# A change to a kernel

A Trainium2 kernel in raw Bass. Each change is traced through the code before it is run; then its result is given, and at the end why.

## The inputs

The reference program's inputs, by name, type and shape:

~~~text
x: float32 [32, 128, 128]
itok_B_0_2: int32 [32]
itok_B_0_7: int32 [32]
fside_BxSxS_0: float32 [32, 128, 128]
itok_B_0_5: int32 [32]
L0_cond_W1: float32 [128, 32]
L0_cond_b1: float32 [32]
L0_cond_v: float32 [32]
L1_cond_weight: float32 [8, 128, 128]
L1_cond_bias: float32 [8, 128]
L2_cond_wi: float32 [5, 128, 512]
L2_cond_wo: float32 [5, 512, 128]
L2_cond_swi: float32 [2, 128, 512]
L2_cond_swo: float32 [2, 512, 128]
L2_cond_g1: float32 [384, 128]
L2_cond_g2: float32 [128, 3]
L3_cond_braak_embed: float32 [6, 128]
~~~

## The kernel

This version passes the check below. Parts that the changes do not touch are left out, as marked.

~~~python
from contextlib import ExitStack
import concourse.bass as bass
from concourse import mybir
F32 = mybir.dt.float32
F32R = mybir.dt.float32r
BF16 = mybir.dt.bfloat16
I32 = mybir.dt.int32
ALU = mybir.AluOpType
ACT = mybir.ActivationFunctionType
AX = mybir.AxisListType.X
GS = 4
NEG = -1e30
# ... lines 13 to 15 left out
        self.first = isinstance(number, int) and number == 0
        self.fresh = isinstance(turn, int) and turn == 0
def fixed(n):
    return Group(n, n % 2, n // 2)
def looped(i, off):
    return Group(i * 2 + off, off % 2, i + off // 2)
def build(nc, x, tok_mask, tok_subj, side, tok_stage, w1, b1, v, subj_w, subj_b, wi, wo, swi, swo, g1, g2, embed, out):
    B, S, D = x.shape
    A = w1.shape[1]
    NSUB = subj_w.shape[0]
    NEXP, _, F = wi.shape
    NSTAGE = embed.shape[0]
    NSH = swi.shape[0]
    FC = F // 128
    NG = B // GS
    EX = 1 + NSH
    CH = EX * FC
# ... lines 33 to 35 left out
    with ExitStack() as ctx:
        def sb(name, shape, dt=F32):
            return ctx.enter_context(nc.sbuf_tensor(name, shape, dt))
        def sem(name):
            return ctx.enter_context(nc.semaphore(name))
        def sems(name, n=2):
            return [sem(f"{name}{i}") for i in range(n)]
        ident = sb("ident", [128, 128])
        identb = sb("identb", [128, 128], BF16)
        ones = sb("ones", [128, 128])
        masks = sb("masks", [128, NEXP, S], BF16)
        toks = sb("toks", [1, 3, B], I32)
        tokb = sb("tokb", [128, 2, B], I32)
# ... lines 49 to 52 left out
        is1 = sb("is1", [128, B])
        up = sb("up", [128, 1])
        down = sb("down", [128, 1])
        cnt = sb("cnt", [128, B])
        onehot = sb("onehot", [NSUB, B])
# ... lines 58 to 65 stand in the diff
        swi_in = sb("swi_in", [128, NSH, F])
        swi_h = sb("swi_h", [128, NSH, F], F32R)
        swi_l = sb("swi_l", [128, NSH, F], F32R)
        swo_in = sb("swo_in", [128, NSH, FC, D])
        swo_h = sb("swo_h", [128, NSH, FC, D], F32R)
        swo_l = sb("swo_l", [128, NSH, FC, D], F32R)
        g1_sb = sb("g1_sb", [128, EX, D])
        g2_sb = sb("g2_sb", [128, EX])
        x_in = [sb(f"x_in{p}", [128, GS, D]) for p in range(2)]
        mask_in = [sb(f"mask_in{p}", [128, GS, S], BF16) for p in range(2)]
        wsub = [sb(f"wsub{p}", [128, GS, D]) for p in range(2)]
        wi_in = [sb(f"wi_in{p}", [128, GS, F]) for p in range(2)]
        wo_in = [sb(f"wo_in{p}", [128, GS, FC, D]) for p in range(2)]
        side_in = [sb(f"side_in{p}", [128, GS, D]) for p in range(2)]
        emb_in = [sb(f"emb_in{p}", [128, GS, S]) for p in range(2)]
        x2t = [sb(f"x2t{p}", [128, GS, S]) for p in range(2)]
        x2h = [sb(f"x2h{p}", [128, N], F32R) for p in range(2)]
        x2l = [sb(f"x2l{p}", [128, N], F32R) for p in range(2)]
        out_sb = sb("out_sb", [128, B, D])
        xt = sb("xt", [128, GS, S])
        th = sb("th", [128, S])
        nmax1 = sb("nmax1", [128, GS])
# ... lines 88 to 90 left out
        p1 = sb("p1", [128, GS, S])
        pn = sb("pn", [128, GS, S])
        pnt = sb("pnt", [128, GS, S])
        x1t = sb("x1t", [128, GS, S])
# ... lines 95 to 97 left out
        eo = sb("eo", [128, EX, GS, S])
# ... lines 99 to 104 left out
        gw = sb("gw", [128, GS, EX])
        x3t = sb("x3t", [128, GS, S])
        kt = sb("kt", [128, GS, S])
        qt = sb("qt", [128, GS, S])
        x3n = sb("x3n", [128, GS, D])
        nmax2 = sb("nmax2", [128, GS])
        sum2 = sb("sum2", [128, GS])
        rec2 = sb("rec2", [128, GS])
        p2 = sb("p2", [128, GS, S])
        p2t = sb("p2t", [128, GS, S])
        def bank(name):
            return ctx.enter_context(nc.psum_tensor(name, [128, GS, S], F32))
        fb = bank("fb")
        kb = bank("kb")
# ... lines 119 to 132 stand in the diff
            sem(n) for n in ("xt_ps", "xt_sb", "z_ps", "th_sb", "sc_ps", "nmax1_sb", "p1_sb", "den1_sb", "rec1_sb",
                             "pn_sb"))
        pnt_ps, pnt_sb, x1_ps, x1_sb, x2_ps, x2_sb, x2h_sb, x2l_sb = (
            sem(n) for n in ("pnt_ps", "pnt_sb", "x1_ps", "x1_sb", "x2_ps", "x2_sb", "x2h_sb", "x2l_sb"))
        h_ps, h_sb, hl_sb, hid_used, eo_sb = (sem(n) for n in ("h_ps", "h_sb", "hl_sb", "hid_used", "eo_sb"))
        g1_ps, gprod_sb, g2_ps, gnmax_sb, gsh_sb, gexp_sb, gsum_sb, grec_sb, gw_sb, x3_sb = (
            sem(n) for n in ("g1_ps", "gprod_sb", "g2_ps", "gnmax_sb", "gsh_sb", "gexp_sb", "gsum_sb", "grec_sb",
                             "gw_sb", "x3_sb"))
        kt_ps, kt_sb, qt_sb, x3n_ps, x3n_sb, at_ps, nmax2_sb, p2_sb, rec2_sb, p2t_ps, p2t_sb, pv_ps, out_rdy = (
            sem(n) for n in ("kt_ps", "kt_sb", "qt_sb", "x3n_ps", "x3n_sb", "at_ps", "nmax2_sb", "p2_sb", "rec2_sb",
                             "p2t_ps", "p2t_sb", "pv_ps", "out_rdy"))
        def flat(t):
# ... lines 145 to 150 stand in the diff
            with eng.Fori(0, (NG - 2 - peeled) // 2) as i:
                for u in range(2):
                    step(looped(i, u), looped(i, u + 1), looped(i, u + 2))
            for g in range(NG - 1 - peeled, NG - 1):
                step(fixed(g - 1), fixed(g), fixed(g + 1))
            step(fixed(NG - 2), fixed(NG - 1), None)
            back(fixed(NG - 1))
        block = ctx.enter_context(nc.Block())
        @block.sync
        def _(sp):
# ... lines 161 to 175 stand in the diff
                    sp.wait_ge(hid_used, CH * (g.n - 2) + FC)
                for b in range(GS):
                    sp.dma_start(wi_in[g.p][:, b, :],
                                 wi[bass.ds(kinds[b], 1)].rearrange("o d f -> d (o f)")).then_inc(ld_wi[g.p], 16)
# ... lines 180 to 182 left out
            def load_back(g):
                stages = picks(g, 2, NSTAGE)
                if not g.fresh or not isinstance(g.n, int):
                    sp.wait_ge(h_ps, CH * g.n + 1)
                sp.dma_start(side_in[g.p][:],
                             side[bass.ds(g.n * GS, GS)].rearrange("b s d -> s b d")).then_inc(ld_side[g.p], 16)
# ... lines 189 to 219 stand in the diff
                load_back(gm)
# ... lines 221 to 229 stand in the diff
            nc.gpsimd.memset(masks[:], 0.0).then_inc(pool_set, 1)
            nc.gpsimd.iota(row_i[:], pattern=[[0, 1]], base=0, channel_multiplier=1).then_inc(pool_set, 1)
            nc.gpsimd.memset(ones[:], 1.0).then_inc(pool_set, 1)
            pool.wait_ge(pool_set, 4)
            nc.gpsimd.affine_select(out=ident[:], in_=ident[:], compare_op=ALU.not_equal, fill=1.0, base=0,
                                    pattern=[[-1, 128]], channel_multiplier=1).then_inc(ident_set, 1)
            nc.gpsimd.affine_select(out=masks[:, 0, :], in_=masks[:, 0, :], compare_op=ALU.is_ge, fill=NEG, base=0,
                                    pattern=[[-1, S]], channel_multiplier=1).then_inc(masks_set, 1)
            nc.gpsimd.affine_select(out=masks[:, 1, :], in_=masks[:, 1, :], compare_op=ALU.is_ge, fill=NEG, base=0,
                                    pattern=[[1, S]], channel_multiplier=-1).then_inc(masks_set, 1)
# ... lines 240 to 287 stand in the diff
                    act.wait_ge(h_ps, CH * (g.n - 1))
                nc.scalar.activation(x2h[g.p][:], flat(x2t[g.p]), ACT.Identity).then_inc(x2h_sb, 1)
            def hidden(g, c):
                act.wait_ge(h_ps, CH * g.n + c + 1)
# ... lines 292 to 300 left out
            def gate(g):
                act.wait_ge(gsh_sb, g.n + 1)
                nc.scalar.activation(gexp[:], gsh[:], ACT.Exp).then_inc(gexp_sb, 1)
            def copy_kt(g):
# ... lines 305 to 330 stand in the diff
                for c in range(CH):
                    hidden(gm, c)
# ... lines 333 to 383 stand in the diff
                                        ALU.is_equal).then_inc(onehot_set, 1)
                nc.vector.tensor_scalar(is0[:], tokf[:, 0, :], 0.0, None, ALU.is_equal).then_inc(cnt_set, 1)
                nc.vector.tensor_scalar(is1[:], tokf[:, 0, :], 1.0, None, ALU.is_equal).then_inc(cnt_set, 1)
                nc.vector.tensor_scalar(up[:], row[:], 1.0, float(2 - S), ALU.mult, ALU.add).then_inc(cnt_set, 1)
                nc.vector.tensor_scalar(down[:], row[:], -1.0, 1.0, ALU.mult, ALU.add).then_inc(cnt_set, 1)
                dve.wait_ge(cnt_set, 4)
                nc.vector.tensor_scalar(cnt[:], is0[:], up[:, 0:1], float(S - 1), ALU.mult, ALU.add).then_inc(cnt_set, 1)
# ... lines 391 to 396 stand in the diff
                    nc.vector.tensor_tensor(subj_t[:, half, :], hb[n][:],
                                            ident[:].rearrange("p (o s) -> p o s", o=1).to_broadcast([128, GS, S]),
                                            ALU.add).then_inc(subj_set, 1)
                dve.wait_ge(bias_ps, 1)
# ... lines 401 to 407 stand in the diff
                dve.wait_ge(den1_sb, g.n + 1)
                nc.vector.reciprocal(rec1[:], den1[:]).then_inc(rec1_sb, 1)
                dve.wait_ge(rec1_sb, g.n + 1)
                for b in range(GS):
                    nc.vector.scalar_tensor_tensor(out=pn[:, b, :], in0=p1[:, b, :], scalar=rec1[:, b:b + 1],
                                                   in1=ident[:], op0=ALU.mult, op1=ALU.add).then_inc(pn_sb, 1)
            def add_bias(g):
# ... lines 415 to 421 stand in the diff
                dve.wait_ge(h_sb, CH * g.n + c + 1)
                nc.vector.scalar_tensor_tensor(out=h_lo[c % NH][:], in0=flat(hb[c % NH]), scalar=0.0,
                                               in1=h_hi[c % NH][:].bitcast(F32), op0=ALU.max,
# ... lines 425 to 431 left out
            def gate2(g):
                dve.wait_ge(g2_ps, g.n + 1)
                logits = gb[:, 1, 0:GS * EX].rearrange("p (b e) -> p b e", e=EX)
                nc.vector.tensor_reduce(gnmax[:], logits, AX, ALU.max, negate=True).then_inc(gnmax_sb, 1)
# ... lines 436 to 442 stand in the diff
                nc.vector.reciprocal(grec[:], gsum[:]).then_inc(grec_sb, 1)
                dve.wait_ge(grec_sb, g.n + 1)
# ... lines 445 to 477 stand in the diff
                for c in range(CH):
# ... lines 479 to 556 stand in the diff
                cols = slice(k * 128, (k + 1) * 128)
                dst = hb[c % NH]
                if c >= NH or not g.first:
                    pe.wait_ge(h_sb, CH * g.n + c + 1 - NH)
# ... lines 561 to 580 left out
            def outp(g, c):
# ... lines 582 to 592 left out
                else:
# ... lines 594 to 597 left out
                    nc.tensor.matmul(flat(acc), swo_h[:, e - 1, k, :], hh, start=k == 0, stop=False)
                    nc.tensor.matmul(flat(acc), swo_l[:, e - 1, k, :], hh, start=False, stop=False)
                    m = nc.tensor.matmul(flat(acc), swo_h[:, e - 1, k, :], hl, start=False, stop=k == FC - 1)
                m.then_inc(hid_used, 1)
            def gate1(g):
                pe.wait_ge(eo_sb, EX * (g.n + 1))
                if g.first:
                    pe.wait_ge(ld_gate, 32)
                    pe.wait_ge(bias_set, 1)
                for e in range(EX):
                    m = nc.tensor.matmul(gb[:, 0, 0:GS], g1_sb[:, e, :], eo[:, e, :, 0], start=e == 0, stop=e == EX - 1)
                m.then_inc(g1_ps, 1)
            def gate2(g):
                pe.wait_ge(gprod_sb, g.n + 1)
                nc.tensor.matmul(gb[:, 1, 0:GS * EX], ones[:], gprod[:].rearrange("p b e -> p (b e)"),
                                 start=True, stop=True).then_inc(g2_ps, 1)
            def key_turn(g):
                pe.wait_ge(ld_side[g.p], 16 * (g.turn + 1))
# ... lines 616 to 678 stand in the diff
                            z(gf)
                        if c == 2:
                            scores1(gf)
                        if c == 5:
                            pn_turn(gf)
                        if c == 6:
                            pooled(gf)
# ... lines 686 to 698 stand in the diff
        "L2_cond_g2", "L3_cond_braak_embed"]
def kernel(**inputs):
    import concourse.bacc as bacc
# ... lines 702 to 712 left out
~~~

## The check

Each version is built for the chip and then run in the instruction-level simulator with its race detector on. The run must end, and the outputs must be finite and agree with the reference within bounds. A version can fail by a data race, a semaphore race, a deadlock, NaN or inf, wrong values, a read of memory that it has not written, or a refusal by the build. The simulator fills memory that was never written with NaN and refuses most reads of bytes that still belong to an earlier tile. The race detector takes semaphore waits and drains, with what follows from them, as order. Queue order serves between TensorE's matmuls and transposes, except in the row-tile case below; on another engine it does not order a compute instruction's write after an earlier compute instruction's read, whatever the distance. It also counts as data races, when nothing orders them, two engines on one PSUM bank and 32-partition quadrant, reads included; two matmuls from different row tiles of one tiling mode into one bank and quadrant; and two Pool instructions in which different Q7 cores both read or both write the same 16 partitions, the cores being counted from each operand's start partition. A wait on an engine's compute instruction covers its earlier compute instructions. Most reads of SBUF or PSUM bytes last written under another tensor's name are refused, padding included.

## Change 1, to the kernel above

~~~diff
--- before.py
+++ after.py
@@ -58,8 +58,10 @@
         bias_rows = sb("bias_rows", [NSUB, D])
         bias = sb("bias", [128, B])
         w1p = sb("w1p", [128, GS, 128])
-        b1c = sb("b1c", [128, 1])
-        vcol = sb("vcol", [128, 1])
+        w1_in = sb("w1_in", [128, A])
+        rows_in = sb("rows_in", [1, 2, A])
+        rows_rep = sb("rows_rep", [1, 2, GS, A])
+        cols = sb("cols", [128, 2])
         vp = sb("vp", [128, GS, 128])
         subj_in = sb("subj_in", [128, NSUB, D])
         subj_t = sb("subj_t", [128, NSUB, D])
@@ -119,14 +121,16 @@
         gb = bank("gb")
         hb = [bank(f"hb{i}") for i in range(NH)]
         ab = [bank(f"ab{i}") for i in range(2)]
-        ld_tok, ld_w1, ld_subj, ld_small, ld_swi, ld_swo, ld_gate = (
-            sem(n) for n in ("ld_tok", "ld_w1", "ld_subj", "ld_small", "ld_swi", "ld_swo", "ld_gate"))
+        ld_tok, ld_tokb, ld_w1, ld_rows, ld_subj, ld_bias, ld_swi, ld_swo, ld_gate = (
+            sem(n) for n in ("ld_tok", "ld_tokb", "ld_w1", "ld_rows", "ld_subj", "ld_bias", "ld_swi", "ld_swo",
+                             "ld_gate"))
         ld_x, ld_mask, ld_wsub, ld_wi, ld_wo, ld_side, ld_emb = (
             sems(n) for n in ("ld_x", "ld_mask", "ld_wsub", "ld_wi", "ld_wo", "ld_side", "ld_emb"))
         st_out = sem("st_out")
-        pool_set, masks_set, ident_set, tok_set, cnt_set, w1p_zero, vp_zero, vp_set, onehot_set = (
-            sem(n) for n in ("pool_set", "masks_set", "ident_set", "tok_set", "cnt_set", "w1p_zero", "vp_zero",
-                             "vp_set", "onehot_set"))
+        pool_set, masks_set, ident_set, tok_set, cnt_set, pads_zero, w1p_set, rows_set, cols_ps, cols_set, vp_set = (
+            sem(n) for n in ("pool_set", "masks_set", "ident_set", "tok_set", "cnt_set", "pads_zero", "w1p_set",
+                             "rows_set", "cols_ps", "cols_set", "vp_set"))
+        onehot_set = sem("onehot_set")
         bias_ps, bias_set, subj_ps, subj_set, sw_hi, sw_lo = (
             sem(n) for n in ("bias_ps", "bias_set", "subj_ps", "subj_set", "sw_hi", "sw_lo"))
         xt_ps, xt_sb, z_ps, th_sb, sc_ps, nmax1_sb, p1_sb, den1_sb, rec1_sb, pn_sb = (
@@ -145,6 +149,15 @@
             return t[:].rearrange("p b s -> p (b s)")
         def acc_of(g, e):
             return ab[(EX * g.p + e) % 2]
+        ALL = slice(0, GS)
+        def one(b):
+            return slice(b, b + 1)
+        def count(samples):
+            return samples.stop - samples.start
+        def front_bank(g):
+            return kb if isinstance(g.n, int) and g.n == 1 else fb
+        def back_bank(g, b):
+            return (fb, hb[0], hb[1], hb[2])[b] if isinstance(g.n, int) and g.n == NG - 1 else kb
         def pipeline(eng, front, step, back, peeled=0):
             front(fixed(0))
             step(None, fixed(0), fixed(1))
@@ -161,15 +174,20 @@
             def picks(g, row, count):
                 return [sp.value_load(toks[0:1, row, bass.ds(g.n * GS + b, 1)], min_val=0, max_val=count - 1)
                         for b in range(GS)]
+            def load_x(g):
+                sp.dma_start(x_in[g.p][:], x[bass.ds(g.n * GS, GS)].rearrange("b s d -> s b d")).then_inc(ld_x[g.p], 16)
+            def load_mask(g, kinds):
+                for b in range(GS):
+                    sp.dma_start(mask_in[g.p][:, b, :], masks[:, bass.ds(kinds[b], 1), :]).then_inc(ld_mask[g.p], 16)
+            def load_wsub(g, subjs):
+                for b in range(GS):
+                    sp.dma_start(wsub[g.p][:, b, :], subj_t[:, bass.ds(subjs[b], 1), :]).then_inc(ld_wsub[g.p], 16)
             def load_front(g):
                 kinds, subjs = picks(g, 0, NEXP), picks(g, 1, NSUB)
-                if not g.fresh:
-                    sp.wait_ge(x2_ps, g.n - 1)
-                sp.dma_start(x_in[g.p][:], x[bass.ds(g.n * GS, GS)].rearrange("b s d -> s b d")).then_inc(ld_x[g.p], 16)
-                for b in range(GS):
-                    sp.dma_start(mask_in[g.p][:, b, :], masks[:, bass.ds(kinds[b], 1), :]).then_inc(ld_mask[g.p], 16)
-                for b in range(GS):
-                    sp.dma_start(wsub[g.p][:, b, :], subj_t[:, bass.ds(subjs[b], 1), :]).then_inc(ld_wsub[g.p], 16)
+                sp.wait_ge(x2_ps, g.n - 1)
+                load_x(g)
+                load_mask(g, kinds)
+                load_wsub(g, subjs)
             def load_mid(g):
                 kinds = picks(g, 0, NEXP)
                 if not g.fresh:
@@ -189,31 +207,26 @@
                 for b in range(GS):
                     sp.dma_start(emb_in[g.p][:, b, :],
                                  embed[bass.ds(stages[b], 1)].to_broadcast([128, S])).then_inc(ld_emb[g.p], 16)
-            def store(g):
-                sp.wait_ge(out_rdy, GS * (g.n + 1))
-                sp.dma_start(out[bass.ds(g.n * GS, GS)].rearrange("b s d -> s b d"), out_sb[:, bass.ds(g.n * GS, GS), :]).then_inc(st_out, 16)
+            def store(g, b, count):
+                sp.dma_start(out[bass.ds(g.n * GS + b, count)].rearrange("b s d -> s b d"),
+                             out_sb[:, bass.ds(g.n * GS + b, count), :]).then_inc(st_out, 16)
             def front(g):
-                sp.dma_start(x_in[0][:], x[0:GS].rearrange("b s d -> s b d")).then_inc(ld_x[0], 16)
+                load_x(g)
                 for n, t in enumerate((tok_mask, tok_subj, tok_stage)):
                     sp.dma_start(toks[:, n, :], t.rearrange("(a b) -> a b", a=1)).then_inc(ld_tok, 16)
+                sp.dma_start(subj_in[:], subj_w.rearrange("s o h -> o s h")).then_inc(ld_subj, 16)
                 for n, t in enumerate((tok_mask, tok_subj)):
-                    sp.dma_start(tokb[:, n, :], t.rearrange("(a b) -> a b", a=1).to_broadcast([128, B])).then_inc(ld_tok, 16)
-                sp.dma_start(subj_in[:], subj_w.rearrange("s o h -> o s h")).then_inc(ld_subj, 16)
-                sp.wait_ge(ld_tok, 80)
+                    sp.dma_start(tokb[:, n, :], t.rearrange("(a b) -> a b", a=1).to_broadcast([128, B])).then_inc(ld_tokb, 16)
+                sp.wait_ge(ld_tok, 48)
+                kinds, subjs = picks(g, 0, NEXP), picks(g, 1, NSUB)
+                sp.wait_ge(masks_set, 3)
+                load_mask(g, kinds)
+                load_x(fixed(1))
+                load_mask(fixed(1), picks(fixed(1), 0, NEXP))
+                sp.wait_ge(subj_set, 2)
+                load_wsub(g, subjs)
                 load_mid(g)
-                sp.wait_ge(masks_set, 3)
-                for b in range(GS):
-                    kind = sp.value_load(toks[0:1, 0, b:b + 1], min_val=0, max_val=NEXP - 1)
-                    sp.dma_start(mask_in[0][:, b, :], masks[:, bass.ds(kind, 1), :]).then_inc(ld_mask[0], 16)
-                sp.wait_ge(subj_set, 2)
-                for b in range(GS):
-                    subj = sp.value_load(toks[0:1, 1, b:b + 1], min_val=0, max_val=NSUB - 1)
-                    sp.dma_start(wsub[0][:, b, :], subj_t[:, bass.ds(subj, 1), :]).then_inc(ld_wsub[0], 16)
-                sp.dma_start(swi_in[:], swi.rearrange("e d f -> d e f")).then_inc(ld_swi, 16)
-                sp.dma_start(swo_in[:], swo.rearrange("e (c f) d -> f e c d", c=FC)).then_inc(ld_swo, 16)
-                sp.dma_start(g1_sb[:], g1.rearrange("(c k) d -> k c d", c=EX)).then_inc(ld_gate, 16)
-                sp.dma_start(g2_sb[:], g2).then_inc(ld_gate, 16)
-                load_front(fixed(1))
+                load_wsub(fixed(1), picks(fixed(1), 1, NSUB))
             def step(gb_, gm, gf):
                 if gf is not None:
                     load_mid(gf)
@@ -221,9 +234,14 @@
                 if gf is not None and not (isinstance(gf.n, int) and gf.n == NG - 1):
                     load_front(Group(gf.n + 1, 1 - gf.p, gf.turn + gf.p))
                 if gb_ is not None:
-                    store(gb_)
-            pipeline(sp, front, step, store, peeled=2)
-            sp.wait_ge(st_out, 16 * NG)
+                    sp.wait_ge(out_rdy, GS * (gb_.n + 1))
+                    store(gb_, 0, GS)
+            def back(g):
+                for b in range(GS):
+                    sp.wait_ge(out_rdy, GS * g.n + b + 1)
+                    store(g, b, 1)
+            pipeline(sp, front, step, back, peeled=2)
+            sp.wait_ge(st_out, 16 * (NG - 1 + GS))
         @block.gpsimd
         def _(pool):
             nc.gpsimd.memset(ident[:], 0.0).then_inc(pool_set, 1)
@@ -240,48 +258,56 @@
             nc.gpsimd.affine_select(out=masks[:, 2:NEXP, :], in_=masks[:, 2:NEXP, :], compare_op=ALU.not_equal,
                                     fill=NEG, base=0, pattern=[[0, NEXP - 2], [-1, S]],
                                     channel_multiplier=1).then_inc(masks_set, 1)
+            pool.dma_start(bias_rows[:], subj_b).then_inc(ld_bias, 16)
+            pool.dma_start(swi_in[:], swi.rearrange("e d f -> d e f")).then_inc(ld_swi, 16)
+            pool.dma_start(swo_in[:], swo.rearrange("e (c f) d -> f e c d", c=FC)).then_inc(ld_swo, 16)
+            pool.dma_start(g1_sb[:], g1.rearrange("(c k) d -> k c d", c=EX)).then_inc(ld_gate, 16)
+            pool.dma_start(g2_sb[:], g2).then_inc(ld_gate, 16)
             def split_x2(g):
                 pool.wait_ge(x2h_sb, g.n + 1)
                 if not g.fresh:
                     pool.wait_ge(h_ps, CH * (g.n - 1))
                 nc.gpsimd.tensor_tensor(x2l[g.p][:], flat(x2t[g.p]), x2h[g.p][:].bitcast(F32),
                                         ALU.subtract).then_inc(x2l_sb, 1)
-            def query(g):
-                pool.wait_ge(x3_sb, EX * GS * (g.n + 1))
+            def query(g, samples=ALL):
+                pool.wait_ge(x3_sb, EX * (GS * g.n + samples.stop))
                 pool.wait_ge(ld_emb[g.p], 16 * GS * (g.turn + 1))
-                nc.gpsimd.tensor_tensor(qt[:], x3t[:], emb_in[g.p][:], ALU.add).then_inc(qt_sb, 1)
+                nc.gpsimd.tensor_tensor(qt[:, samples, :], x3t[:, samples, :], emb_in[g.p][:, samples, :],
+                                        ALU.add).then_inc(qt_sb, count(samples))
             def step(gb_, gm, gf):
                 if gb_ is not None:
                     query(gb_)
-                if gf is not None:
+                if gf is not None and not gf.fresh:
                     split_x2(gf)
-            pipeline(pool, split_x2, step, query)
+            def front(g):
+                split_x2(g)
+                split_x2(fixed(1))
+            def back(g):
+                for b in range(GS):
+                    query(g, one(b))
+            pipeline(pool, front, step, back)
         @block.scalar
         def _(act):
-            act.dma_start(bias_rows[:], subj_b).then_inc(ld_small, 16)
-            for b in range(GS):
-                act.dma_start(b1c[b * A:(b + 1) * A, :], b1.rearrange("(a o) -> a o", o=1)).then_inc(ld_small, 16)
-                act.dma_start(vcol[b * A:(b + 1) * A, :], v.rearrange("(a o) -> a o", o=1)).then_inc(ld_small, 16)
-            act.wait_ge(w1p_zero, 1)
-            for b in range(GS):
-                act.dma_start(w1p[:, b, b * A:(b + 1) * A], w1).then_inc(ld_w1, 16)
+            act.dma_start(w1_in[:], w1).then_inc(ld_w1, 16)
+            for n, t in enumerate((b1, v)):
+                act.dma_start(rows_in[:, n, :], t.rearrange("(o a) -> o a", o=1)).then_inc(ld_rows, 16)
             def copy_xt(g):
                 act.wait_ge(xt_ps, g.n + 1)
-                nc.scalar.copy(flat(xt), flat(fb)).then_inc(xt_sb, 1)
+                nc.scalar.copy(flat(xt), flat(front_bank(g))).then_inc(xt_sb, 1)
             def tanh(g):
                 act.wait_ge(z_ps, g.n + 1)
-                nc.scalar.activation(th[:], fb[:, 0, :], ACT.Tanh, bias=b1c[:, 0:1]).then_inc(th_sb, 1)
+                nc.scalar.activation(th[:], front_bank(g)[:, 0, :], ACT.Tanh, bias=cols[:, 0:1]).then_inc(th_sb, 1)
             def exp1(g):
                 act.wait_ge(nmax1_sb, g.n + 1)
                 for b in range(GS):
-                    nc.scalar.activation(p1[:, b, :], fb[:, b, :], ACT.Exp, bias=nmax1[:, b:b + 1],
+                    nc.scalar.activation(p1[:, b, :], front_bank(g)[:, b, :], ACT.Exp, bias=nmax1[:, b:b + 1],
                                          accum_out=sum1[:, b:b + 1]).then_inc(p1_sb, 1)
             def copy_pnt(g):
                 act.wait_ge(pnt_ps, g.n + 1)
-                nc.scalar.copy(flat(pnt), flat(fb)).then_inc(pnt_sb, 1)
+                nc.scalar.copy(flat(pnt), flat(front_bank(g))).then_inc(pnt_sb, 1)
             def copy_x1(g):
                 act.wait_ge(x1_ps, g.n + 1)
-                nc.scalar.copy(flat(x1t), flat(fb)).then_inc(x1_sb, 1)
+                nc.scalar.copy(flat(x1t), flat(front_bank(g))).then_inc(x1_sb, 1)
             def split_x2(g):
                 act.wait_ge(x2_sb, g.n + 1)
                 if not g.fresh:
@@ -305,26 +331,33 @@
                 act.wait_ge(kt_ps, g.n + 1)
                 nc.scalar.copy(flat(kt), flat(kb)).then_inc(kt_sb, 1)
             def copy_x3n(g):
-                act.wait_ge(x3n_ps, g.n + 1)
+                act.wait_ge(x3n_ps, GS * (g.n + 1))
                 nc.scalar.copy(flat(x3n), flat(kb)).then_inc(x3n_sb, 1)
-            def exp2(g):
-                act.wait_ge(nmax2_sb, g.n + 1)
-                for b in range(GS):
-                    nc.scalar.activation(p2[:, b, :], kb[:, b, :], ACT.Exp, bias=nmax2[:, b:b + 1],
+            def exp2(g, samples=ALL):
+                act.wait_ge(nmax2_sb, GS * g.n + samples.stop)
+                for b in range(samples.start, samples.stop):
+                    nc.scalar.activation(p2[:, b, :], back_bank(g, b)[:, b, :], ACT.Exp, bias=nmax2[:, b:b + 1],
                                          accum_out=sum2[:, b:b + 1]).then_inc(p2_sb, 1)
-            def copy_p2t(g):
-                act.wait_ge(p2t_ps, g.n + 1)
-                nc.scalar.copy(flat(p2t), flat(kb)).then_inc(p2t_sb, 1)
+            def copy_p2t(g, samples=ALL):
+                act.wait_ge(p2t_ps, GS * g.n + samples.stop)
+                nc.scalar.copy(p2t[:, samples, :], back_bank(g, samples.start)[:, samples, :]
+                               ).then_inc(p2t_sb, count(samples))
             def front(g):
-                act.wait_ge(ld_small, 16 * (1 + 2 * GS))
+                h = fixed(1)
                 copy_xt(g)
+                act.wait_ge(cols_set, 1)
                 tanh(g)
+                copy_xt(h)
                 exp1(g)
+                tanh(h)
                 copy_pnt(g)
+                exp1(h)
                 copy_x1(g)
+                copy_pnt(h)
                 split_x2(g)
                 act.wait_ge(ld_swi, 16)
                 nc.scalar.activation(swi_h[:], swi_in[:], ACT.Identity).then_inc(sw_hi, 1)
+                copy_x1(h)
                 act.wait_ge(ld_swo, 16)
                 nc.scalar.activation(swo_h[:], swo_in[:], ACT.Identity).then_inc(sw_hi, 1)
             def step(gb_, gm, gf):
@@ -333,51 +366,71 @@
                     if c % FC == 2 and c > FC:
                         expert_out(gm, c // FC - 1)
                     if gb_ is not None:
-                        if c == 1:
+                        if c == 2:
                             gate(gb_)
                             copy_kt(gb_)
-                        if c == 4:
+                        if c == 5:
                             copy_x3n(gb_)
-                        if c == 6:
+                        if c == 7:
                             exp2(gb_)
-                        if c == 8:
+                        if c == 9:
                             copy_p2t(gb_)
-                    if gf is not None:
+                    if gf is not None and gf.fresh:
+                        if c == 1:
+                            split_x2(gf)
+                    elif gf is not None:
                         if c == 0:
                             copy_xt(gf)
-                        if c == 2:
+                        if c == 1:
                             tanh(gf)
                         if c == 3:
                             exp1(gf)
                         if c == 5:
                             copy_pnt(gf)
-                        if c == 7:
+                        if c == 6:
                             copy_x1(gf)
-                        if c == 9:
+                        if c == 8:
                             split_x2(gf)
                 expert_out(gm, EX - 1)
             def back(g):
+                copy_kt(g)
                 gate(g)
-                copy_kt(g)
+                exp2(g, one(0))
+                exp2(g, one(1))
+                copy_p2t(g, one(0))
+                exp2(g, one(2))
+                copy_p2t(g, one(1))
+                exp2(g, one(3))
                 copy_x3n(g)
-                exp2(g)
-                copy_p2t(g)
+                copy_p2t(g, one(2))
+                copy_p2t(g, one(3))
             pipeline(act, front, step, back)
         @block.vector
         def _(dve):
             def setup():
-                nc.vector.memset(w1p[:], 0.0).then_inc(w1p_zero, 1)
-                nc.vector.memset(vp[:], 0.0).then_inc(vp_zero, 1)
+                nc.vector.memset(rows_rep[:], 0.0).then_inc(pads_zero, 1)
+                nc.vector.memset(w1p[:], 0.0).then_inc(pads_zero, 1)
+                nc.vector.memset(vp[:], 0.0).then_inc(pads_zero, 1)
+                dve.wait_ge(ld_rows, 32)
+                dve.wait_ge(pads_zero, 3)
+                nc.vector.tensor_tensor(rows_rep[:], rows_rep[:],
+                                        rows_in[:].rearrange("o n (u a) -> o n u a", u=1)
+                                        .to_broadcast([1, 2, GS, A]), ALU.add).then_inc(rows_set, 1)
+                dve.wait_ge(ld_w1, 16)
+                for b in range(GS):
+                    nc.vector.tensor_copy(w1p[:, b, b * A:(b + 1) * A], w1_in[:]).then_inc(w1p_set, 1)
+                dve.wait_ge(cols_ps, 2)
+                nc.vector.tensor_copy(cols[:], gb[:, 2, 0:2]).then_inc(cols_set, 1)
+                dve.wait_ge(cols_set, 1)
+                for b in range(GS):
+                    rows = slice(b * A, (b + 1) * A)
+                    nc.vector.tensor_scalar(vp[rows, b, :], vp[rows, b, :], cols[rows, 1:2], None,
+                                            ALU.add).then_inc(vp_set, 1)
                 dve.wait_ge(ident_set, 1)
                 nc.vector.tensor_copy(identb[:], ident[:]).then_inc(ident_set, 1)
+                dve.wait_ge(pool_set, 4)
                 nc.vector.tensor_copy(row[:], row_i[:]).then_inc(tok_set, 1)
-                dve.wait_ge(vp_zero, 1)
-                dve.wait_ge(ld_small, 16 * (1 + 2 * GS))
-                for b in range(GS):
-                    rows = slice(b * A, (b + 1) * A)
-                    nc.vector.tensor_scalar(vp[rows, b, :], vp[rows, b, :], vcol[rows, 0:1], None,
-                                            ALU.add).then_inc(vp_set, 1)
-                dve.wait_ge(ld_tok, 80)
+                dve.wait_ge(ld_tokb, 32)
                 nc.vector.tensor_copy(tokf[:], tokb[:]).then_inc(tok_set, 1)
                 dve.wait_ge(tok_set, 2)
                 nc.vector.tensor_scalar(onehot[:], tokf[0:NSUB, 1, :], row[0:NSUB, 0:1], None,
@@ -391,6 +444,7 @@
                 dve.wait_ge(cnt_set, 5)
                 nc.vector.scalar_tensor_tensor(out=cnt[:], in0=is1[:], scalar=down[:, 0:1], in1=cnt[:],
                                                op0=ALU.mult, op1=ALU.add).then_inc(cnt_set, 1)
+            def subjects():
                 for n in range(2):
                     dve.wait_ge(subj_ps, n + 1)
                     half = slice(n * NSUB // 2, (n + 1) * NSUB // 2)
@@ -401,7 +455,7 @@
                 nc.vector.tensor_copy(bias[:], gb[:, 0, 0:B]).then_inc(bias_set, 1)
             def max1(g):
                 dve.wait_ge(sc_ps, g.n + 1)
-                nc.vector.tensor_reduce(nmax1[:], fb[:], AX, ALU.max, negate=True).then_inc(nmax1_sb, 1)
+                nc.vector.tensor_reduce(nmax1[:], front_bank(g)[:], AX, ALU.max, negate=True).then_inc(nmax1_sb, 1)
             def norm1(g):
                 dve.wait_ge(p1_sb, GS * (g.n + 1))
                 nc.vector.tensor_tensor(den1[:], sum1[:], cnt[:, bass.ds(g.n * GS, GS)], ALU.mult).then_inc(den1_sb, 1)
@@ -415,7 +469,7 @@
                 dve.wait_ge(x2_ps, g.n + 1)
                 if not g.fresh:
                     dve.wait_ge(x3_sb, EX * GS * (g.n - 1))
-                nc.vector.tensor_tensor(x2t[g.p][:], fb[:],
+                nc.vector.tensor_tensor(x2t[g.p][:], front_bank(g)[:],
                                         bias[:, bass.ds(g.n * GS, GS)].rearrange("p (b o) -> p b o", o=1)
                                         .to_broadcast([128, GS, S]), ALU.add).then_inc(x2_sb, 1)
             def hidden_low(g, c):
@@ -436,7 +490,7 @@
                 dve.wait_ge(gnmax_sb, g.n + 1)
                 nc.vector.tensor_tensor(gsh[:], logits, gnmax[:].rearrange("p (b o) -> p b o", o=1)
                                         .to_broadcast([128, GS, EX]), ALU.add).then_inc(gsh_sb, 1)
-            def gate3(g):
+            def gate3(g, mixed=True):
                 dve.wait_ge(gexp_sb, g.n + 1)
                 nc.vector.tensor_reduce(gsum[:], gexp[:], AX, ALU.add).then_inc(gsum_sb, 1)
                 dve.wait_ge(gsum_sb, g.n + 1)
@@ -445,33 +499,44 @@
                 nc.vector.tensor_tensor(gw[:], gexp[:], grec[:].rearrange("p (b o) -> p b o", o=1)
                                         .to_broadcast([128, GS, EX]), ALU.mult).then_inc(gw_sb, 1)
                 dve.wait_ge(gw_sb, g.n + 1)
+                if not mixed:
+                    return
                 for e in range(EX):
                     for b in range(GS):
-                        if e:
-                            dve.wait_ge(x3_sb, EX * GS * g.n + GS * (e - 1) + b + 1)
-                        nc.vector.scalar_tensor_tensor(out=x3t[:, b, :], in0=eo[:, e, b, :], scalar=gw[:, b, e:e + 1],
-                                                       in1=(x3t if e else x2t[g.p])[:, b, :], op0=ALU.mult,
-                                                       op1=ALU.add).then_inc(x3_sb, 1)
-            def max2(g):
-                dve.wait_ge(at_ps, g.n + 1)
-                nc.vector.tensor_reduce(nmax2[:], kb[:], AX, ALU.max, negate=True).then_inc(nmax2_sb, 1)
-            def norm2(g):
-                dve.wait_ge(p2_sb, GS * (g.n + 1))
-                nc.vector.reciprocal(rec2[:], sum2[:]).then_inc(rec2_sb, 1)
-            def result(g):
-                dve.wait_ge(pv_ps, g.n + 1)
+                        mix(g, b, e, EX * GS * g.n + GS * (e - 1) + b + 1)
+            def mix(g, b, e, before):
+                if e:
+                    dve.wait_ge(x3_sb, before)
+                nc.vector.scalar_tensor_tensor(out=x3t[:, b, :], in0=eo[:, e, b, :], scalar=gw[:, b, e:e + 1],
+                                               in1=(x3t if e else x2t[g.p])[:, b, :], op0=ALU.mult,
+                                               op1=ALU.add).then_inc(x3_sb, 1)
+            def max2(g, samples=ALL):
+                dve.wait_ge(at_ps, GS * g.n + samples.stop)
+                nc.vector.tensor_reduce(nmax2[:, samples], back_bank(g, samples.start)[:, samples, :], AX, ALU.max,
+                                        negate=True).then_inc(nmax2_sb, count(samples))
+            def norm2(g, samples=ALL):
+                dve.wait_ge(p2_sb, GS * g.n + samples.stop)
+                nc.vector.reciprocal(rec2[:, samples], sum2[:, samples]).then_inc(rec2_sb, count(samples))
+            def result(g, samples=ALL):
+                dve.wait_ge(pv_ps, GS * g.n + samples.stop)
                 dve.wait_ge(x3n_sb, g.n + 1)
-                dve.wait_ge(rec2_sb, g.n + 1)
-                for b in range(GS):
-                    nc.vector.scalar_tensor_tensor(out=out_sb[:, bass.ds(g.n * GS + b, 1), :], in0=kb[:, b, :], scalar=rec2[:, b:b + 1],
+                dve.wait_ge(rec2_sb, GS * g.n + samples.stop)
+                for b in range(samples.start, samples.stop):
+                    nc.vector.scalar_tensor_tensor(out=out_sb[:, bass.ds(g.n * GS + b, 1), :],
+                                                   in0=back_bank(g, b)[:, b, :], scalar=rec2[:, b:b + 1],
                                                    in1=x3n[:, b, :], op0=ALU.mult, op1=ALU.add).then_inc(out_rdy, 1)
             def front(g):
+                h = fixed(1)
                 setup()
                 max1(g)
                 norm1(g)
+                subjects()
+                max1(h)
+                norm1(h)
                 add_bias(g)
                 dve.wait_ge(sw_hi, 1)
                 nc.vector.tensor_tensor(swi_l[:], swi_in[:], swi_h[:].bitcast(F32), ALU.subtract).then_inc(sw_lo, 1)
+                add_bias(h)
                 dve.wait_ge(sw_hi, 2)
                 nc.vector.tensor_tensor(swo_l[:], swo_in[:], swo_h[:].bitcast(F32), ALU.subtract).then_inc(sw_lo, 1)
             def step(gb_, gm, gf):
@@ -479,78 +544,102 @@
                     if c >= FC:
                         hidden_low(gm, c)
                     if gb_ is not None:
-                        if c == 0:
+                        if c == 1:
                             gate1(gb_)
-                        if c == 1:
+                        if c == 2:
                             gate2(gb_)
-                            gate3(gb_)
-                        if c == 5:
-                            max2(gb_)
-                        if c == 7:
-                            norm2(gb_)
-                        if c == 10:
-                            result(gb_)
-                    if gf is not None:
+                    if gf is not None and not gf.fresh:
                         if c == 2:
                             max1(gf)
                         if c == 4:
                             norm1(gf)
+                        if c == 7:
+                            add_bias(gf)
+                    if gb_ is not None:
+                        if c == 2:
+                            gate3(gb_)
+                        if c == 6:
+                            max2(gb_)
                         if c == 8:
-                            add_bias(gf)
+                            norm2(gb_)
+                if gb_ is not None:
+                    result(gb_)
             def back(g):
+                def shares(b):
+                    for e in range(EX):
+                        mix(g, b, e, EX * (GS * g.n + b) + e)
                 gate1(g)
                 gate2(g)
-                gate3(g)
-                max2(g)
-                norm2(g)
-                result(g)
+                gate3(g, mixed=False)
+                shares(0)
+                shares(1)
+                max2(g, one(0))
+                shares(2)
+                max2(g, one(1))
+                shares(3)
+                norm2(g, one(0))
+                max2(g, one(2))
+                norm2(g, one(1))
+                max2(g, one(3))
+                result(g, one(0))
+                norm2(g, one(2))
+                result(g, one(1))
+                norm2(g, one(3))
+                result(g, one(2))
+                result(g, one(3))
             pipeline(dve, front, step, back)
         @block.tensor
         def _(pe):
-            def setup():
-                pe.wait_ge(ident_set, 2)
+            def columns():
+                pe.wait_ge(rows_set, 1)
+                pe.wait_ge(pool_set, 4)
+                for n in range(2):
+                    nc.tensor.matmul(gb[:, 2, n:n + 1], rows_rep[:, n].rearrange("o b a -> o (b a)"), ones[0:1, 0:1],
+                                     start=True, stop=True).then_inc(cols_ps, 1)
+            def subjects():
                 pe.wait_ge(ld_subj, 16)
                 for n in range(NSUB):
                     t = nc.tensor.transpose(hb[n // GS][:, n % GS, :], subj_in[:, n, :], ident[:])
                     if n % GS == GS - 1:
                         t.then_inc(subj_ps, 1)
                 pe.wait_ge(onehot_set, 1)
-                pe.wait_ge(ld_small, 16 * (1 + 2 * GS))
+                pe.wait_ge(ld_bias, 16)
+                pe.wait_ge(cols_set, 1)
                 nc.tensor.matmul(gb[:, 0, 0:B], bias_rows[:], onehot[:], start=True, stop=True).then_inc(bias_ps, 1)
             def x_turn(g):
                 pe.wait_ge(ld_x[g.p], 16 * (g.turn + 1))
-                if not g.first:
+                if not g.fresh:
                     pe.wait_ge(x2_sb, g.n)
                 for b in range(GS):
-                    t = nc.tensor.transpose(fb[:, b, :], x_in[g.p][:, b, :], ident[:])
+                    t = nc.tensor.transpose(front_bank(g)[:, b, :], x_in[g.p][:, b, :], ident[:])
                 t.then_inc(xt_ps, 1)
             def z(g):
                 pe.wait_ge(xt_sb, g.n + 1)
                 for b in range(GS):
-                    m = nc.tensor.matmul(fb[:, 0, :], w1p[:, b, :], xt[:, b, :], start=b == 0, stop=b == GS - 1)
+                    m = nc.tensor.matmul(front_bank(g)[:, 0, :], w1p[:, b, :], xt[:, b, :], start=b == 0, stop=b == GS - 1)
                 m.then_inc(z_ps, 1)
             def scores1(g):
                 pe.wait_ge(th_sb, g.n + 1)
                 pe.wait_ge(ld_mask[g.p], 16 * GS * (g.turn + 1))
                 for b in range(GS):
-                    nc.tensor.matmul(fb[:, b, :], identb[:], mask_in[g.p][:, b, :], start=True, stop=False)
-                    m = nc.tensor.matmul(fb[:, b, :], vp[:, b, :], th[:], start=False, stop=True)
+                    nc.tensor.matmul(front_bank(g)[:, b, :], identb[:], mask_in[g.p][:, b, :], start=True, stop=False)
+                    m = nc.tensor.matmul(front_bank(g)[:, b, :], vp[:, b, :], th[:], start=False, stop=True)
                 m.then_inc(sc_ps, 1)
             def pn_turn(g):
                 pe.wait_ge(pn_sb, GS * (g.n + 1))
                 for b in range(GS):
-                    t = nc.tensor.transpose(fb[:, b, :], pn[:, b, :], ident[:])
+                    t = nc.tensor.transpose(front_bank(g)[:, b, :], pn[:, b, :], ident[:])
                 t.then_inc(pnt_ps, 1)
             def pooled(g):
                 pe.wait_ge(pnt_sb, g.n + 1)
                 for b in range(GS):
-                    m = nc.tensor.matmul(fb[:, b, :], x_in[g.p][:, b, :], pnt[:, b, :], start=True, stop=True)
+                    m = nc.tensor.matmul(front_bank(g)[:, b, :], x_in[g.p][:, b, :], pnt[:, b, :], start=True, stop=True)
                 m.then_inc(x1_ps, 1)
             def subject(g):
                 pe.wait_ge(x1_sb, g.n + 1)
                 pe.wait_ge(ld_wsub[g.p], 16 * GS * (g.turn + 1))
                 for b in range(GS):
-                    m = nc.tensor.matmul(fb[:, b, :], wsub[g.p][:, b, :], x1t[:, b, :], start=True, stop=True)
+                    m = nc.tensor.matmul(front_bank(g)[:, b, :], wsub[g.p][:, b, :], x1t[:, b, :], start=True, stop=True)
                 m.then_inc(x2_ps, 1)
             def hid(g, c):
                 e, k = c // FC, c % FC
@@ -616,63 +705,75 @@
                 for b in range(GS):
                     t = nc.tensor.transpose(kb[:, b, :], side_in[g.p][:, b, :], ident[:])
                 t.then_inc(kt_ps, 1)
-            def x3_turn(g):
-                pe.wait_ge(x3_sb, EX * GS * (g.n + 1))
+            def x3_turn(g, samples=ALL):
+                pe.wait_ge(x3_sb, EX * (GS * g.n + samples.stop))
                 pe.wait_ge(kt_sb, g.n + 1)
-                for b in range(GS):
+                for b in range(samples.start, samples.stop):
                     t = nc.tensor.transpose(kb[:, b, :], x3t[:, b, :], ident[:])
-                t.then_inc(x3n_ps, 1)
-            def scores2(g):
-                pe.wait_ge(qt_sb, g.n + 1)
-                pe.wait_ge(x3n_sb, g.n + 1)
-                for b in range(GS):
-                    m = nc.tensor.matmul(kb[:, b, :], qt[:, b, :], kt[:, b, :], start=True, stop=True)
-                m.then_inc(at_ps, 1)
-            def p2_turn(g):
-                pe.wait_ge(p2_sb, GS * (g.n + 1))
-                for b in range(GS):
-                    t = nc.tensor.transpose(kb[:, b, :], p2[:, b, :], ident[:])
-                t.then_inc(p2t_ps, 1)
-            def attend(g):
-                pe.wait_ge(p2t_sb, g.n + 1)
-                for b in range(GS):
-                    m = nc.tensor.matmul(kb[:, b, :], p2t[:, b, :], side_in[g.p][:, b, :], start=True, stop=True)
-                m.then_inc(pv_ps, 1)
+                t.then_inc(x3n_ps, count(samples))
+            def scores2(g, samples=ALL):
+                pe.wait_ge(qt_sb, GS * g.n + samples.stop)
+                if back_bank(g, 0) is kb:
+                    pe.wait_ge(x3n_sb, g.n + 1)
+                for b in range(samples.start, samples.stop):
+                    m = nc.tensor.matmul(back_bank(g, b)[:, b, :], qt[:, b, :], kt[:, b, :], start=True, stop=True)
+                m.then_inc(at_ps, count(samples))
+            def p2_turn(g, samples=ALL):
+                pe.wait_ge(p2_sb, GS * g.n + samples.stop)
+                for b in range(samples.start, samples.stop):
+                    t = nc.tensor.transpose(back_bank(g, b)[:, b, :], p2[:, b, :], ident[:])
+                t.then_inc(p2t_ps, count(samples))
+            def attend(g, samples=ALL):
+                pe.wait_ge(p2t_sb, GS * g.n + samples.stop)
+                for b in range(samples.start, samples.stop):
+                    m = nc.tensor.matmul(back_bank(g, b)[:, b, :], p2t[:, b, :], side_in[g.p][:, b, :],
+                                         start=True, stop=True)
+                m.then_inc(pv_ps, count(samples))
             def front(g):
+                h = fixed(1)
+                pe.wait_ge(ident_set, 1)
+                x_turn(g)
+                columns()
+                pe.wait_ge(w1p_set, GS)
+                z(g)
+                x_turn(h)
+                pe.wait_ge(vp_set, GS)
                 pe.wait_ge(ident_set, 2)
-                x_turn(g)
-                pe.wait_ge(ld_w1, 16 * GS)
-                z(g)
-                setup()
-                pe.wait_ge(vp_set, GS)
                 scores1(g)
+                subjects()
+                z(h)
                 pn_turn(g)
+                scores1(h)
                 pooled(g)
+                pn_turn(h)
                 pe.wait_ge(bias_set, 1)
                 subject(g)
+                pooled(h)
+                pe.wait_ge(subj_set, 2)
             def step(gb_, gm, gf):
                 for c in range(CH + 2):
-                    if c == 0:
-                        pe.wait_ge(subj_set, 2)
+                    if c == CH and gb_ is not None:
+                        attend(gb_)
                     if c < CH:
                         hid(gm, c)
                     if c >= 2:
                         outp(gm, c - 2)
                     if gb_ is not None:
-                        if c == 0:
+                        if c == 1:
                             gate1(gb_)
-                        if c == 1:
+                        if c == 2:
                             gate2(gb_)
                             key_turn(gb_)
-                        if c == 4:
+                        if c == 5:
                             x3_turn(gb_)
-                        if c == 5:
+                        if c == 6:
                             scores2(gb_)
                         if c == 8:
                             p2_turn(gb_)
-                        if c == 9:
-                            attend(gb_)
-                    if gf is not None:
+                    if gf is not None and gf.fresh:
+                        if c == 0:
+                            subject(gf)
+                    elif gf is not None:
                         if c == 0:
                             x_turn(gf)
                         if c == 1:
@@ -686,13 +787,17 @@
                         if c == 7:
                             subject(gf)
             def back(g):
+                pe.wait_ge(out_rdy, GS * g.n)
+                key_turn(g)
                 gate1(g)
                 gate2(g)
-                key_turn(g)
-                x3_turn(g)
-                scores2(g)
-                p2_turn(g)
-                attend(g)
+                for b in range(GS + 2):
+                    if b < GS:
+                        x3_turn(g, one(b))
+                        scores2(g, one(b))
+                    if b >= 2:
+                        p2_turn(g, one(b - 2))
+                        attend(g, one(b - 2))
             pipeline(pe, front, step, back)
 _INS = ["x", "itok_B_0_2", "itok_B_0_7", "fside_BxSxS_0", "itok_B_0_5", "L0_cond_W1", "L0_cond_b1", "L0_cond_v",
         "L1_cond_weight", "L1_cond_bias", "L2_cond_wi", "L2_cond_wo", "L2_cond_swi", "L2_cond_swo", "L2_cond_g1",
~~~

### Trace

1. Hunks in order.
- SBUF: b1c and vcol go; w1_in, rows_in, rows_rep and cols come (about 1.4 KiB per partition).
- Semaphores: ld_tokb, ld_rows, ld_bias, pads_zero, w1p_set, rows_set, cols_ps and cols_set are new.
- Helpers: `front_bank` puts group 1 in kb; `back_bank` gives each sample of group NG-1 its own bank of fb, hb[0..2].
- SP: loads of groups 0 and 1 interleave; the last group is stored per sample.
- Pool: issues setup DMAs; splits group 1 in front; last query per sample.
- Act, DVE, PE: groups 0 and 1 interleave in front, step slots move, the last group runs per sample.

2. New setup data. DVE zeroes rows_rep, w1p and vp, then `dve.wait_ge(ld_rows, 32)` (two DMAs) and `dve.wait_ge(pads_zero, 3)`. The add writes rows_rep; PE waits rows_set and `pool_set, 4` for ones. Each matmul is K=1, M=128, N=1 from partition 0 into gb[:,2,n]. The second start clears bits, not data. DVE waits `cols_ps, 2`, copies cols; vp waits `cols_set, 1`. Act's `act.wait_ge(cols_set, 1)` precedes tanh. Partition b*A+a of `cols[:, 0:1]` holds b1[a], as b1c did. PE's next write to gb, the bias matmul, waits cols_set, so the bank is clear. w1p copies wait ld_w1 and pads_zero; z waits `w1p_set, GS`.

3. Does setup deadlock? PE: x_turn(0) needs ident_set 1 and ld_x; columns needs rows_set. DVE makes rows_set and w1p before waiting on cols_ps. identb comes after cols, and PE waits `ident_set, 2` only after z(0). DVE's increment of ident_set follows its own wait for 1, so value 1 is Pool's alone. No cycle appears.

4. Front interleave with single buffers, group 0 then h=1.
- xt: copy_xt(1) follows tanh(0), which waited z_ps 1, so z(0) has read xt.
- th: tanh(1) follows exp1(0), which waited nmax1_sb 1, from max1 after sc_ps 1.
- nmax1: max1(1) follows norm1(0), which waited p1_sb 4.
- p1, sum1: exp1(1) follows copy_pnt(0), waiting pnt_ps 1, after pn_sb 4, so norm1(0) is done.
- pn, den1, rec1: norm1(1) waits p1_sb 8, hence the same chain, including the transposes that read pn.
- pnt: copy_pnt(1) follows copy_x1(0), which waited x1_ps 1.
- x1t: copy_x1(1) follows split_x2(0), which waited x2_sb 1, hence x2_ps 1.

5. Banks in front. Group 0 uses fb, group 1 kb, and each reuse waits the reader: xt_sb, th_sb, pn_sb, pnt_sb, x1_sb. Subject transposes fill hb[0..1]; PE waits `subj_set, 2` before step, so hid starts after the reads. Is cnt visible to norm1(0), now ahead of subjects? p1_sb follows nmax1_sb, a DVE increment after the cnt write, which covers it. bias reaches add_bias through bias_set, PE and x2_ps.

6. Does the crossing from front into step close on itself? DVE add_bias(1) waits x2_ps 2, issued by PE subject(1) at c=0 of step(None,0,1), after hid(0,0). That needs x1_sb 2: Act's copy_x1(1) comes after split_x2(0) and swi_h, before swo_h. DVE before it needs only sw_hi 1. ld_wsub[1] is on SP's queue after subj_set 2, which DVE made earlier. Act's split_x2(1) at c=1 waits x2_sb 2; PE does not need it in that step. Pool does split(0), then split(1), and the step skips fresh. hid's left-out waits are not seen; its c=0 operand is the routed expert's by index, since shared weights use e-1.

7. SP. load_front now always waits x2_ps n-1; its first caller is group 2, with wait 1, so pooled(0) and subject(0) have read x_in[0] and wsub[0]. Group 1's loads are first writes. st_out gets NG-1 group stores and GS sample stores: 16*(NG-1+GS), the wait.

8. A middle trip, gb_=n. PE: gate1 c=1, gate2 and key_turn c=2, x3_turn 5, scores2 6, p2_turn 8, attend at c=CH.
Is kb free for key_turn(n), when result(n-1) moved to the end of the step? PE gate2 waits gprod_sb, made by DVE gate1 at c=1 of this step, after result(n-1) on that queue; a wait on it covers the result. At n=0 it covers add_bias(1)'s read of kb too.
x_turn(2) waits x2_sb 2, fb free.
side_in: load_back(n+2) waits hid(n+2,0), which PE issues after attend(n) in the former step.
p2t, x3n and rec2: copy_p2t(n) waits PE's p2_turn(n), after attend(n-1); copy_x3n(n) follows x3_sb of n, after result(n-1); norm2(n) waits p2_sb, behind nmax2_sb of n.

9. Slots against deadlock. DVE c=2: gate2, max1(gf), gate3. scores1 needs th from Act c=1; gexp comes from Act c=2, which needs gsh and kt_ps. Act c=5 copy_x3n needs PE x3_turn at c=5, before pn_turn. Act c=6 copy_x1 needs pooled, after scores2 with x3n_sb from c=5. Act c=7 exp2 needs DVE max2 at c=6. DVE add_bias at c=7 needs subject at PE c=7. Every need is met at an equal or earlier slot, with producers first. expert_out's waits on eo are left out; at c%FC==2 with FC of 4 it follows copy_x3n, hence the mixes that read eo.

10. Last group. PE waits `out_rdy, GS*g.n`, so kb is free. fb's last reader was add_bias(NG-1); hb's readers finish before the gate, whose x3_sb leads to qt_sb. hb[2] needs NH of at least 3, declared out of sight; fb, kb, gb and two ab leave three banks.
Counts: mix waits EX*(GS*n+b)+e, exactly the increments so far; query and x3_turn wait EX*(GS*n+b+1).
PE order: x3 0, sc 0; x3 1, sc 1; x3 2, sc 2, p2 0, attend 0. attend(0) needs copy_p2t(0), behind exp2(1), behind max2(1), whose scores are issued. attend(1) needs exp2(2): max2(2) waits at_ps 3 and norm2(0). attend(2) needs exp2(3), copy_x3n and copy_p2t(2); x3n_ps is complete at b=3. result(0) comes after max2(3), and its x3n_sb comes from copy_x3n, behind exp2(3), which needs max2(3). It drains.
Bank conflicts: after copy_kt, kb takes only x3 transposes until copy_x3n, which waits all four; samples use separate banks, each reuse behind p2_sb or p2t_sb.

11. Increments of `count(samples)`=4 on engine instructions: the Trainium skill's summary gives compute increments as 1. Every wait for such a whole-group increment counts in fours, so arithmetic holds; whether the builder objects to 4 is not shown. The name `cols` inside hid is local to it, and DVE's setup assigns no cols.

12. Nothing traced is unordered or cyclic. The riskiest access is key_turn's write of kb after the late result; gate2's `pe.wait_ge(gprod_sb, g.n + 1)` closes it. The remaining doubt is the increment of four and the left-out waits. The forecast is that it passes.

Verdict before the run: it passes the check (chance of passing: 85 in 100).

### Result

The version failed with a data race.

~~~text
RaceCondition: Single-core race (core 0)
READ(g1_sb) without proper synchronization with prior op WRITE(g1_sb) that updates ld_gate to 16, but this READ only waited on ld_gate >= 0. The prior op is SDMA packets on SWDGE queue 0 (qPoolDynamic) engines 0,1,2,3,4,5,6,7,8,9,10,11,12,13,14,15 (#3 on engine 0).
Prior Instruction I-1826 :  PL DMACopy out=[dt.float32@g1_sb_set:[[384, 128], [128, 3], [1, 128]]] in=[dt.float32@in_L2_cond_g1_set:[[128, 128], [16384, 3], [1, 128]]] queue=qPoolDynamic mode=Copy oob_is_err=True cce_op=AluOpType.bypass single_packet=False ant_dge_precooked=False  update:S[ld_gate]+=16
Current Instruction I-3080 :  PE Matmult wait:S[eo_sb]>=R[PE_tmp_3077] out=[dt.float32@gb_set:[[512, 128], [1, 4]]] in=[dt.float32@eo_set:[[1536, 128], [128, 4]], dt.float32@g1_sb_set:[[384, 128], [1, 128]]] start_tensor_calc=True stop_tensor_calc=False tile_size=(128, 128) tile_position=(0, 0) 
~~~

## Trying a fix

The message names a PE matmul of `gate1` that reads `g1_sb` with `ld_gate` waited only to 0, while the write raises it to 16. The second gate load makes the full count 32. PE's `pe.wait_ge(ld_gate, 32)` stands under `if g.first:`, true only for the integer number 0. Group 0 reaches `gate1` as `looped(i, 0)`, with number `i * 2`, so the wait is never emitted. Before, the gate loads preceded `load_front(fixed(1))` on SP's queue, and waits for those later loads likely gave the order. The change's `pool.dma_start(g1_sb[:]` takes that away. A repair can make PE wait for 32 before the loop. The end of PE's `front` does so once. DVE's use of `g2_sb` is left out; it likely follows `g1_ps` and is covered too.

~~~diff
--- before.py
+++ after.py
@@ -751,4 +751,5 @@
                 pooled(h)
                 pe.wait_ge(subj_set, 2)
+                pe.wait_ge(ld_gate, 32)
             def step(gb_, gm, gf):
                 for c in range(CH + 2):
~~~

Both gate loads are issued by Pool before `split_x2`, behind no wait on PE, so the new wait cannot close a cycle. Two increments of 16 make exactly 32, and every later `gate1` follows on PE's queue. The other moved loads keep waits that are emitted: `ld_bias`, `ld_swi`, `ld_swo`. What remains is DVE's left-out `gate1`, and a fault in the middle trips or the last group that this early stop hid. Chance of passing: 85 in 100.

The patched version passed the check.

The pass confirms that one wait for 32 in PE's `front` orders the reads of `g1_sb`; it was not run on a chip. The patch cures the fault and keeps the loads on Pool. PE now enters its first step only once both gate loads have landed. The guarded waits in `gate1` stay as dead lines and could go. That DVE's read of `g2_sb` follows `g1_ps` rests on left-out lines, as the try says.

## Why change 1 failed

The deciding rule is in the check's wording: the detector takes semaphore waits and drains, with what follows from them, as order, so a read of DMA-written bytes must follow a wait or a drain that covers that DMA.

In the passing kernel the cover was likely indirect. SP issued the gate loads before `load_front(fixed(1))`, and PE's `x_turn` waits for `ld_x[1]`. By the Trainium skill's DMA page, a semaphore write lands after all earlier writes of its SDMA engine. On Pool the gate loads come last, so the Act waits on `ld_swi` and `ld_swo` do not cover them.

On a chip (not run) a late load would let the gate read whatever `g1_sb` held before it; the DMA page offers only the completion semaphore as order. How often that would happen is not settled.

The trace in hindsight. No step visited `ld_gate`. Step 1 noted "Pool: issues setup DMAs", yet no later step asked who waits for the gate loads, though their issuer changed from SP to Pool. Step 8 walked a middle trip of `gate1` and passed over its read of `g1_sb`. Evaluating `g.first` for `looped(i, 0)`, with `i` the runtime `Fori` variable, from `def looped` and the `self.first` line, shows that it is False. Listing the loads removed from SP's `front`, ahead of `load_front(fixed(1))`, would have shown the likely accidental cover that went with them.

Step 12's "Nothing traced is unordered or cyclic" is false: step 8 had walked `gate1`, whose read of `g1_sb` no wait ordered after its load. That read, not key_turn's write of kb, was the access at risk, and the forecast of a pass was wrong. Step 11's doubt about increments of four names no fault: the patched version keeps them and passed the check, which settles nothing for a chip.

To carry over. When a change moves a load to another issuing engine, find the wait before its first read and evaluate any Python `if` around that wait for the group objects the loop really passes. A guard for group 0 that tests for an int is dead when group 0 comes from the runtime loop.
